# Reordering the start-up of a pipelined LSTM (early transposes, weight splits, first projections) and simplifying the sync engine's chunk loads and stores

A Trainium2 kernel in raw Bass, reviewed for correctness before it was run.

## The reference

~~~python
import numpy as np
import jax
import jax.numpy as jnp
def _softmax(x, axis=-1):
    return jax.nn.softmax(x, axis=axis)
def _gelu(x):
    return jax.nn.gelu(x, approximate=True)
def _silu(x):
    return jax.nn.silu(x)
def _sigmoid(x):
    return jax.nn.sigmoid(x)
def _layernorm(x, axis=-1, eps=1e-05):
    m = jnp.mean(x, axis=axis, keepdims=True)
    v = jnp.var(x, axis=axis, keepdims=True)
    return (x - m) / jnp.sqrt(v + eps)
def _scatter_add(tgt, idx, src, axis=0):
    return tgt.at[idx].add(src)
def _segment_sum(src, seg, n):
    return jax.ops.segment_sum(src, seg, n)
kernel_name = 'mk_cond_resid_d1_seqx_r2_45fdf4'
def setup_inputs(seed: int=0):
    np.random.seed(seed)
    _w = jnp.asarray
    def _rec_inputs():
        import jax
        import jax.numpy as jnp
        _rk = jax.random.key(seed)
        x = -0.000125 + 0.9999 * jax.random.normal(jax.random.fold_in(_rk, 1), (32, 512, 512), jnp.float32)
        _lenS = 512 - jax.random.randint(jax.random.fold_in(_rk, 7), (32,), 0, max(1, 512 // 4) + 1, jnp.int32)
        _lenS2 = 512 - jax.random.randint(jax.random.fold_in(_rk, 8), (32,), 0, max(1, 512 // 4) + 1, jnp.int32)
        cond_1024 = -0.00493535 + 1.00056 * jax.random.normal(jax.random.fold_in(_rk, 11), (32, 512), jnp.float32)
        return (x, cond_1024)
    x, cond_1024 = _rec_inputs()
    def _L0_cond_setup():
        import jax, jax.numpy as jnp
        import numpy as np
        import math
        N, T, D, H = (64, 256, 512, 512)
        key = jax.random.key(seed)
        k1, k2, k3, k4 = jax.random.split(key, 4)
        x = jax.random.normal(k1, (N, T, D), dtype=jnp.float32)
        h0 = jax.random.normal(k2, (N, H), dtype=jnp.float32)
        Wx = jax.random.normal(k3, (D, 4 * H), dtype=jnp.float32) / math.sqrt(D)
        Wh = jax.random.normal(k4, (H, 4 * H), dtype=jnp.float32) / math.sqrt(H)
        b = jnp.zeros((4 * H,), dtype=jnp.float32)
        return {'x': x, 'h0': h0, 'Wx': Wx, 'Wh': Wh, 'b': b}
    _L0_cond_all = _L0_cond_setup()
    _L0_cond_in = {k: v for k, v in _L0_cond_all.items() if k in ('Wx', 'Wh', 'b')}
    del _L0_cond_all
    return {'x': x, 'cond_1024': cond_1024, 'L0_cond_Wx': _L0_cond_in['Wx'], 'L0_cond_Wh': _L0_cond_in['Wh'], 'L0_cond_b': _L0_cond_in['b']}
def reference(x, cond_1024, L0_cond_Wx, L0_cond_Wh, L0_cond_b):
    import jax
    import jax.numpy as jnp
    def _L0_cond_ref(x, h0, Wx, Wh, b):
        import jax, jax.numpy as jnp
        import numpy as np
        import math
        N, T, D, H = (64, 256, 512, 512)
        Hdim = h0.shape[1]
        c0 = jnp.zeros_like(h0)
        xW = jnp.einsum('ntd,dk->tnk', x, Wx) + b
        def step(carry, xw_t):
            prev_h, prev_c = carry
            a = xw_t + prev_h @ Wh
            i = jax.nn.sigmoid(a[:, :Hdim])
            f = jax.nn.sigmoid(a[:, Hdim:2 * Hdim])
            o = jax.nn.sigmoid(a[:, 2 * Hdim:3 * Hdim])
            g = jnp.tanh(a[:, 3 * Hdim:])
            next_c = f * prev_c + i * g
            next_h = o * jnp.tanh(next_c)
            return ((next_h, next_c), next_h)
        _, hs = jax.lax.scan(step, (h0, c0), xW)
        return jnp.transpose(hs, (1, 0, 2))
    x = x + _L0_cond_ref(x, cond_1024, L0_cond_Wx, L0_cond_Wh, L0_cond_b)
    return x
_drawn_inputs = setup_inputs
def setup_inputs(seed=0):
    import zlib
    import numpy as np
    out = dict(_drawn_inputs(seed))
    spreads = {'L0_cond_b': (0.0, 0.1)}
    factors = {}
    for name, (base, spread) in spreads.items():
        noise = np.random.default_rng([zlib.crc32(name.encode()), seed]).standard_normal(out[name].shape)
        drawn = base * np.exp(spread * noise) if base else spread * noise
        out[name] = jnp.asarray(drawn.astype(out[name].dtype))
    for name, factor in factors.items():
        out[name] = (out[name] * factor).astype(out[name].dtype)
    return out
~~~

## The kernel before

This version failed with a data race:

~~~text
RaceCondition: Single-core race (core 0)
READ(xT) without proper synchronization with prior op WRITE(xT) which is Activation instruction #27, but this READ is only synchronized with Activation instructions through #25.
Prior Instruction I-2216 : ACT Activation wait:S[xT_in_psum]>=9 out=[dt.float16@xT_set:[[2048, 128], [128, 8], [1, 32]]] in=[dt.float16@xT_ps0_set:[[256, 128], [1, 256]], 0, 1, 0] func=ActivationFunctionType.Copy  update:S[xT_ready]++1
Current Instruction I-475 :  PE Matmult wait:S[xT_ready]>=4 out=[dt.float32@xw_ps0_set:[[512, 128], [1, 512]]] in=[dt.float16@w_hi_set:[[16384, 128], [1, 512]], dt.float16@xT_set:[[2048, 128], [1, 128]]] start_tensor_calc=True stop_tensor_calc=False tile_size=(128, 128) tile_position=(0, 0) 
~~~

~~~python
from contextlib import ExitStack
import concourse.bass as bass
from concourse import mybir
ALU = mybir.AluOpType
ACT = mybir.ActivationFunctionType
F32 = mybir.dt.float32
F16 = mybir.dt.float16
P = 128
GATES = 4
WSCALE = 64.0
BODY = 8
SLOTS = 4
ITEM_AHEAD = 6
XT_AHEAD = 10
SPLIT_AHEAD = 11
HEAD = 10
def lstm_residual(nc, x, h0, w_x, w_h, bias, out):
    N, T, D = x.shape
    H = h0.shape[1]
    J = D // P
    assert D == H and J * N == P and w_x.shape[1] == GATES * H
    G = GATES * P
    GROUP = P // N
    assert GROUP == J and BODY == 2 * GROUP
    RING = BODY * SLOTS
    CHUNKS = T // BODY
    TAIL = 2 * BODY
    assert T % BODY == 0 and T >= 2 * RING and SPLIT_AHEAD < TAIL
    X_DMA = 16 * J
    MOVE_DMA = 16 * GROUP
    UNSCALE = 1.0 / WSCALE
    x_v = [x[:, :, j * P:(j + 1) * P] for j in range(J)]
    out_v = [out[:, :, j * P:(j + 1) * P] for j in range(J)]
    w_v = [w[k * P:(k + 1) * P, :] for w in (w_x, w_h) for k in range(J)]
    with ExitStack() as ctx:
        def sb(name, shape, dt):
            return ctx.enter_context(nc.sbuf_tensor(name, shape, dt))
        def psum(name, shape, dt):
            return ctx.enter_context(nc.psum_tensor(name, shape, dt))
        def sem(name):
            return ctx.enter_context(nc.semaphore(name))
        w_hi = sb("w_hi", [P, 2, J, J, G], F16)
        w_lo = sb("w_lo", [P, 2, J, J, G], F16)
        w_raw = sb("w_raw", [P, J, GATES * H], F32)
        bias_raw = sb("bias_raw", [P, J, G], F32)
        bias_sc = sb("bias_sc", [P, J, G], F32)
        ident = sb("ident", [P, P], F16)
        x_ring = sb("x_ring", [P, RING * P], F32)
        h0_raw = sb("h0_raw", [P, P], F32)
        x_parts = sb("x_parts", [P, 2, 2, P], F16)
        xT = sb("xT", [P, 2, 2, J, GROUP, N], F16)
        xw_stage = sb("xw_stage", [P, 2, G], F32)
        xw = sb("xw", [P, 2, GROUP, G], F32)
        h_hi = sb("h_hi", [P, P], F16)
        h_lo = sb("h_lo", [P, P], F16)
        h_full = sb("h_full", [P, P], F32)
        hT_hi = sb("hT_hi", [P, P], F16)
        hT_lo = sb("hT_lo", [P, P], F16)
        i_f = sb("i_f", [P, 2 * P], F32)
        o_gate = sb("o_gate", [P, P], F32)
        g_c = sb("g_c", [P, 2 * P], F32)
        prods = sb("prods", [P, 2 * P], F32)
        tanh_c = sb("tanh_c", [P, P], F32)
        gates = [psum(f"gates{p}", [P, G], F32) for p in range(2)]
        xw_ps = [psum(f"xw_ps{p}", [P, G], F32) for p in range(2)]
        xT_ps = [psum(f"xT_ps{p}", [P, 2 * P], F16) for p in range(2)]
        hT_hi_ps = psum("hT_hi_ps", [P, P], F16)
        hT_lo_ps = psum("hT_lo_ps", [P, P], F16)
        w_loaded = [sem(f"w_loaded{n}") for n in range(2 * J)]
        bias_loaded = sem("bias_loaded")
        h0_loaded = sem("h0_loaded")
        ident_zeroed = sem("ident_zeroed")
        ident_ready = sem("ident_ready")
        w_hi_ready = sem("w_hi_ready")
        w_lo_ready = sem("w_lo_ready")
        bias_ready = sem("bias_ready")
        banks_open = sem("banks_open")
        c_zeroed = sem("c_zeroed")
        x_loaded = sem("x_loaded")
        out_stored = sem("out_stored")
        x_hi_ready = sem("x_hi_ready")
        x_lo_ready = sem("x_lo_ready")
        xT_in_psum = sem("xT_in_psum")
        xT_ready = sem("xT_ready")
        xw_in_psum = sem("xw_in_psum")
        xw_staged = sem("xw_staged")
        xw_moved = [sem(f"xw_moved{p}") for p in range(2)]
        seeded = sem("seeded")
        gates_ready = sem("gates_ready")
        ifg_ready = sem("ifg_ready")
        o_ready = sem("o_ready")
        prods_ready = sem("prods_ready")
        c_ready = sem("c_ready")
        tanh_c_ready = sem("tanh_c_ready")
        h_hi_ready = sem("h_hi_ready")
        h_full_ready = sem("h_full_ready")
        h_lo_ready = sem("h_lo_ready")
        hT_hi_in_psum = sem("hT_hi_in_psum")
        hT_lo_in_psum = sem("hT_lo_in_psum")
        hT_hi_ready = sem("hT_hi_ready")
        hT_lo_ready = sem("hT_lo_ready")
        out_ready = sem("out_ready")
        block = ctx.enter_context(nc.Block())
        def steps(eng, step):
            with eng.Fori(0, T - TAIL, BODY) as t0:
                for s in range(BODY):
                    step(t0 + s, s, TAIL)
            for t in range(T - TAIL, T):
                step(t, t % BODY, T - 1 - t)
        @block.sync
        def _(sp):
            def in_ring(j, slot):
                rows = x_ring[j * N:(j + 1) * N, bass.ds(slot * (BODY * P), BODY * P)]
                return rows.rearrange("n (t f) -> n t f", f=P)
            def load(c, slot):
                for j in range(J):
                    sp.dma_start(in_ring(j, slot), x_v[j][:, bass.ds(c * BODY, BODY), :]).then_inc(x_loaded, 16)
            def store(c, slot):
                for j in range(J):
                    sp.dma_start(out_v[j][:, bass.ds(c * BODY, BODY), :], in_ring(j, slot)).then_inc(out_stored, 16)
            def move(m, m8):
                j, group = m8 % GROUP, m8 // GROUP
                sp.wait_ge(xw_staged, m + 1)
                for r in range(GROUP):
                    sp.dma_start(xw[j * N:(j + 1) * N, group, r, :],
                                 xw_stage[r * N:(r + 1) * N, m8 % 2, :]).then_inc(xw_moved[m8 % 2], 16)
            def chunk(c, first=False, moves=BODY, loads=True):
                slot = (c + (SLOTS - 1)) % SLOTS
                if not isinstance(c, int):
                    slot = sp.snap(slot, min_val=0, max_val=SLOTS - 1)
                for s in range(BODY):
                    if s < moves:
                        move(c * BODY + s + ITEM_AHEAD, (s + ITEM_AHEAD) % BODY)
                    if s == 3 and not first:
                        sp.wait_ge(out_ready, c * BODY)
                        store(c - 1, slot)
                    if s == 6 and loads:
                        if not first:
                            sp.wait_ge(out_stored, c * X_DMA)
                        sp.wait_ge(x_loaded, (c + (SLOTS - 1)) * X_DMA)
                        load(c + (SLOTS - 1), slot)
            load(0, 0)
            for k in range(J):
                sp.dma_start(w_raw[:, k, :], w_v[k]).then_inc(w_loaded[k], 16)
            sp.wait_ge(x_loaded, X_DMA)
            load(1, 1)
            for k in range(J):
                sp.wait_ge(w_lo_ready, k + 1)
                sp.dma_start(w_raw[:, k, :], w_v[J + k]).then_inc(w_loaded[J + k], 16)
            sp.wait_ge(x_loaded, 2 * X_DMA)
            load(2, 2)
            for m in range(ITEM_AHEAD):
                move(m, m)
            chunk(0, first=True)
            with sp.Fori(1, CHUNKS - (SLOTS - 1)) as c:
                chunk(c)
            for c in range(CHUNKS - (SLOTS - 1), CHUNKS - 1):
                chunk(c, loads=False)
            chunk(CHUNKS - 1, moves=BODY - ITEM_AHEAD, loads=False)
            sp.wait_ge(out_ready, T)
            store(CHUNKS - 1, (CHUNKS - 1) % SLOTS)
            sp.wait_ge(out_stored, CHUNKS * X_DMA)
        @block.gpsimd
        def _(pool):
            for j in range(J):
                pool.dma_start(h0_raw[j * N:(j + 1) * N, :], h0[:, j * P:(j + 1) * P]).then_inc(h0_loaded, 16)
            for j in range(J):
                src = bias.rearrange("(o g f) -> o g f", o=1, g=GATES)[:, :, j * P:(j + 1) * P]
                pool.dma_start(bias_raw[:, j, :].rearrange("p (g f) -> p g f", g=GATES),
                               src.broadcast_to([P, GATES, P])).then_inc(bias_loaded, 16)
            nc.gpsimd.memset(ident[:, :], 0.0).then_inc(ident_zeroed, 1)
            pool.wait_ge(ident_zeroed, 1)
            nc.gpsimd.affine_select(out=ident[:, :], in_=ident[:, :], compare_op=ALU.not_equal, fill=1.0,
                                    base=0, pattern=[[-1, P]], channel_multiplier=1).then_inc(ident_ready, 1)
        @block.tensor
        def _(pe):
            def recur(parity, k, stationary, w, last=False):
                for j in range(J):
                    mm = nc.tensor.matmul(gates[parity][j * N:(j + 1) * N, :], stationary[:, k * N:(k + 1) * N],
                                          w[:, 1, k, j, :], start=False, stop=last, skip_group_check=True)
                return mm
            def project(m8, some):
                j, group = m8 % GROUP, m8 // GROUP
                products = [(k, 0, w_hi) for k in range(J)] + [(k, 0, w_lo) for k in range(J)] \
                    + [(k, 1, w_hi) for k in range(J)]
                for n in range(len(products))[some]:
                    k, part, w = products[n]
                    mm = nc.tensor.matmul(xw_ps[m8 % 2][:, :],
                                          xT[:, group, part, k, :, :].rearrange("f r n -> f (r n)"),
                                          w[:, 0, k, j, :], start=(n == 0), stop=(n == len(products) - 1))
                return mm
            def transpose_x(t, s):
                pe.wait_ge(x_lo_ready, t + 1)
                to = xT_ps[s % 2]
                nc.tensor.transpose(to[:, 0:P], x_parts[:, s % 2, 0, :], ident[:, :])
                nc.tensor.transpose(to[:, P:2 * P], x_parts[:, s % 2, 1, :], ident[:, :]).then_inc(xT_in_psum, 1)
            def transpose_h(ready, part, to, done, count):
                pe.wait_ge(ready, count)
                nc.tensor.transpose(to[:, :], part[:, :], ident[:, :]).then_inc(done, 1)
            def step(t, s, left):
                now = t + 1 if isinstance(t, int) else pe.snap(t + 1)
                pe.wait_ge(seeded, now)
                pe.wait_ge(hT_hi_ready, now)
                for k in range(J):
                    recur(s % 2, k, hT_hi, w_hi)
                for k in range(J):
                    recur(s % 2, k, hT_hi, w_lo)
                pe.wait_ge(hT_lo_ready, now)
                for k in range(J):
                    mm = recur(s % 2, k, hT_lo, w_hi, last=(k == J - 1))
                mm.then_inc(gates_ready, 1)
                m8 = (s + ITEM_AHEAD) % BODY
                if left >= XT_AHEAD:
                    transpose_x(t + XT_AHEAD, s + XT_AHEAD)
                if left >= ITEM_AHEAD:
                    if m8 % GROUP == 0:
                        pe.wait_ge(xT_ready, t + (ITEM_AHEAD + GROUP))
                    project(m8, slice(0, HEAD))
                if left:
                    transpose_h(h_hi_ready, h_hi, hT_hi_ps, hT_hi_in_psum, t + 2)
                if left >= ITEM_AHEAD:
                    project(m8, slice(HEAD, None)).then_inc(xw_in_psum, 1)
                if left:
                    transpose_h(h_lo_ready, h_lo, hT_lo_ps, hT_lo_in_psum, t + 2)
            pe.wait_ge(ident_ready, 1)
            transpose_h(h_hi_ready, h_hi, hT_hi_ps, hT_hi_in_psum, 1)
            transpose_h(h_lo_ready, h_lo, hT_lo_ps, hT_lo_in_psum, 1)
            for t in range(XT_AHEAD):
                if t >= 2:
                    pe.wait_ge(xT_ready, t - 1)
                transpose_x(t, t)
            pe.wait_ge(w_hi_ready, 1)
            for p in range(2):
                mm = nc.tensor.matmul(gates[p][:, :], ident[:, :], w_hi[:, 0, 0, 0, :], start=True, stop=True)
            mm.then_inc(banks_open, 1)
            pe.wait_ge(w_lo_ready, J)
            for m in range(ITEM_AHEAD):
                if m % GROUP == 0:
                    pe.wait_ge(xT_ready, min(m + GROUP, XT_AHEAD))
                if m >= 2:
                    pe.wait_ge(xw_staged, m - 1)
                project(m, slice(None)).then_inc(xw_in_psum, 1)
            pe.wait_ge(w_lo_ready, 2 * J)
            steps(pe, step)
        @block.scalar
        def _(act):
            def seed(t, s):
                if s % GROUP == 0:
                    for p in range(2):
                        act.wait_ge(xw_moved[p], (t + GROUP) * (MOVE_DMA // 2))
                nc.scalar.activation(gates[s % 2][:, :], xw[:, s // GROUP, s % GROUP, :],
                                     ACT.Copy).then_inc(seeded, 1)
            def evacuate_x(t, s):
                act.wait_ge(xT_in_psum, t + 1)
                nc.scalar.activation(xT[:, s // GROUP, :, :, s % GROUP, :],
                                     xT_ps[s % 2][:, :].rearrange("f (a j n) -> f a j n", a=2, j=J),
                                     ACT.Copy).then_inc(xT_ready, 1)
            def evacuate_h(count):
                act.wait_ge(hT_hi_in_psum, count)
                nc.scalar.activation(hT_hi[:, :], hT_hi_ps[:, :], ACT.Copy).then_inc(hT_hi_ready, 1)
            def step(t, s, left):
                act.wait_ge(gates_ready, t + 1)
                bank = gates[s % 2]
                nc.scalar.activation(g_c[:, 0:P], bank[:, 3 * P:4 * P], ACT.Tanh, scale=UNSCALE)
                nc.scalar.activation(i_f[:, :], bank[:, 0:2 * P], ACT.Sigmoid,
                                     scale=UNSCALE).then_inc(ifg_ready, 1)
                nc.scalar.activation(o_gate[:, :], bank[:, 2 * P:3 * P], ACT.Sigmoid,
                                     scale=UNSCALE).then_inc(o_ready, 1)
                act.wait_ge(c_ready, t + 1)
                nc.scalar.activation(tanh_c[:, :], g_c[:, P:2 * P], ACT.Tanh).then_inc(tanh_c_ready, 1)
                if left:
                    evacuate_h(t + 2)
                if left >= 2:
                    seed(t + 2, (s + 2) % BODY)
                if left >= XT_AHEAD:
                    evacuate_x(t + XT_AHEAD, (s + XT_AHEAD) % BODY)
            def split_hi(n):
                act.wait_ge(w_loaded[n], 16)
                src = w_raw[:, n % J, :].rearrange("p (g j f) -> p j g f", g=GATES, j=J)
                dst = w_hi[:, n // J, n % J, :, :].rearrange("p j (g f) -> p j g f", g=GATES)
                for j in range(J):
                    a = nc.scalar.activation(dst[:, j, :, :], src[:, j, :, :], ACT.Copy, scale=WSCALE)
                a.then_inc(w_hi_ready, 1)
            act.preload_act_table_set("sigmoid_and_others")
            evacuate_h(1)
            for t in range(BODY):
                evacuate_x(t, t)
            for n in range(J):
                split_hi(n)
            act.wait_ge(bias_loaded, 16 * J)
            nc.scalar.activation(bias_sc[:, :, :], bias_raw[:, :, :], ACT.Copy, scale=WSCALE).then_inc(bias_ready, 1)
            for t in range(BODY, XT_AHEAD):
                evacuate_x(t, t % BODY)
            for n in range(J, 2 * J):
                split_hi(n)
            act.wait_ge(banks_open, 1)
            seed(0, 0)
            seed(1, 1)
            steps(act, step)
        @block.vector
        def _(dve):
            def in_ring(t):
                return x_ring[:, bass.ds((t % RING) * P, P)]
            def split_x(t, s):
                nc.vector.tensor_copy(x_parts[:, s % 2, 0, :], in_ring(t)).then_inc(x_hi_ready, 1)
                dve.wait_ge(x_hi_ready, t + 1)
                nc.vector.tensor_tensor(x_parts[:, s % 2, 1, :], in_ring(t), x_parts[:, s % 2, 0, :],
                                        ALU.subtract).then_inc(x_lo_ready, 1)
            def stage(m, m8):
                dve.wait_ge(xw_in_psum, m + 1)
                if not isinstance(m, int) or m >= 2:
                    dve.wait_ge(xw_moved[m8 % 2], (m - m8 % 2) * (MOVE_DMA // 2))
                nc.vector.tensor_tensor(xw_stage[:, m8 % 2, :], xw_ps[m8 % 2][:, :], bias_sc[:, m8 % GROUP, :],
                                        ALU.add).then_inc(xw_staged, 1)
            def evacuate_h(count):
                dve.wait_ge(hT_lo_in_psum, count)
                nc.vector.tensor_copy(hT_lo[:, :], hT_lo_ps[:, :]).then_inc(hT_lo_ready, 1)
            def step(t, s, left):
                dve.wait_ge(ifg_ready, t + 1)
                nc.vector.tensor_tensor(prods[:, :], i_f[:, :], g_c[:, :], ALU.mult).then_inc(prods_ready, 1)
                dve.wait_ge(prods_ready, t + 1)
                nc.vector.tensor_tensor(g_c[:, P:2 * P], prods[:, 0:P], prods[:, P:2 * P],
                                        ALU.add).then_inc(c_ready, 1)
                dve.wait_ge(o_ready, t + 1)
                dve.wait_ge(tanh_c_ready, t + 1)
                if left:
                    nc.vector.tensor_tensor(h_hi[:, :], o_gate[:, :], tanh_c[:, :],
                                            ALU.mult).then_inc(h_hi_ready, 1)
                nc.vector.tensor_tensor(h_full[:, :], o_gate[:, :], tanh_c[:, :],
                                        ALU.mult).then_inc(h_full_ready, 1)
                dve.wait_ge(h_full_ready, t + 1)
                if left:
                    dve.wait_ge(h_hi_ready, t + 2)
                    nc.vector.tensor_tensor(h_lo[:, :], h_full[:, :], h_hi[:, :],
                                            ALU.subtract).then_inc(h_lo_ready, 1)
                    evacuate_h(t + 2)
                if left >= ITEM_AHEAD:
                    stage(t + ITEM_AHEAD, (s + ITEM_AHEAD) % BODY)
                if left >= SPLIT_AHEAD:
                    if (s + SPLIT_AHEAD) % BODY == 0:
                        dve.wait_ge(x_loaded, (t + (SPLIT_AHEAD + BODY)) * (X_DMA // BODY))
                    split_x(t + SPLIT_AHEAD, s + SPLIT_AHEAD)
                nc.vector.tensor_tensor(in_ring(t), in_ring(t), h_full[:, :], ALU.add).then_inc(out_ready, 1)
            def split_lo(n):
                dve.wait_ge(w_hi_ready, n + 1)
                src = w_raw[:, n % J, :].rearrange("p (g j f) -> p j g f", g=GATES, j=J)
                hi = w_hi[:, n // J, n % J, :, :].rearrange("p j (g f) -> p j g f", g=GATES)
                lo = w_lo[:, n // J, n % J, :, :].rearrange("p j (g f) -> p j g f", g=GATES)
                for j in range(J):
                    v = nc.vector.scalar_tensor_tensor(out=lo[:, j, :, :], in0=src[:, j, :, :], scalar=WSCALE,
                                                       in1=hi[:, j, :, :], op0=ALU.mult, op1=ALU.subtract)
                v.then_inc(w_lo_ready, 1)
            def split_prologue(t):
                if t >= 2:
                    dve.wait_ge(xT_in_psum, t - 1)
                split_x(t, t)
            nc.vector.memset(g_c[:, P:2 * P], 0.0).then_inc(c_zeroed, 1)
            dve.wait_ge(h0_loaded, 16 * J)
            nc.vector.tensor_copy(h_hi[:, :], h0_raw[:, :]).then_inc(h_hi_ready, 1)
            dve.wait_ge(h_hi_ready, 1)
            nc.vector.tensor_tensor(h_lo[:, :], h0_raw[:, :], h_hi[:, :], ALU.subtract).then_inc(h_lo_ready, 1)
            evacuate_h(1)
            dve.wait_ge(x_loaded, X_DMA)
            for t in range(BODY):
                split_prologue(t)
            for n in range(J):
                split_lo(n)
            dve.wait_ge(x_loaded, 2 * X_DMA)
            for t in range(BODY, SPLIT_AHEAD):
                split_prologue(t)
            dve.wait_ge(bias_ready, 1)
            for m in range(ITEM_AHEAD):
                stage(m, m)
                if m < J:
                    split_lo(J + m)
            dve.wait_ge(c_zeroed, 1)
            steps(dve, step)
_INS = ['x', 'cond_1024', 'L0_cond_Wx', 'L0_cond_Wh', 'L0_cond_b']
def kernel(**inputs):
    import numpy as _np
    import concourse.bacc as _bacc
    from concourse import mybir as _mybir
    from concourse.bass_utils import run_bass_kernel_spmd as _run
    nc = _bacc.Bacc("TRN2", target_bir_lowering=False, num_devices=1)
    arrays, args = {}, []
    for name in _INS:
        a = _np.ascontiguousarray(inputs[name])
        arrays[f"in_{name}_dram"] = a
        args.append(nc.dram_tensor(f"in_{name}_dram", a.shape, _mybir.dt.from_np(a.dtype), kind="ExternalInput").ap())
    o = nc.dram_tensor("out_0_dram", inputs['x'].shape, _mybir.dt.float32, kind="ExternalOutput").ap()
    lstm_residual(nc, *args, o)
    r = _run(nc, [arrays], core_ids=[0])
    return r.results[0]["out_0_dram"]
~~~

## The change

The kernel runs a 512-step LSTM with residual on hand-placed semaphores, projecting x in groups of four timesteps ahead of the recurrence. This version holds back the ninth and tenth x transposes until the projections that read the first xT buffer have been issued. To make that order feasible it moves two recurrent-weight splits ahead of those evacuations on ScalarE and moves the eleventh x split behind the first six stagings on VectorE. The sync engine now snaps its slot and time offsets once per chunk and drops an `x_loaded` wait that the pipeline already implies.

~~~diff
--- before.py
+++ after.py
@@ -111,45 +111,45 @@
         def _(sp):
             def in_ring(j, slot):
                 rows = x_ring[j * N:(j + 1) * N, bass.ds(slot * (BODY * P), BODY * P)]
                 return rows.rearrange("n (t f) -> n t f", f=P)
-            def load(c, slot):
+            def load(slot, t0):
                 for j in range(J):
-                    sp.dma_start(in_ring(j, slot), x_v[j][:, bass.ds(c * BODY, BODY), :]).then_inc(x_loaded, 16)
-            def store(c, slot):
+                    sp.dma_start(in_ring(j, slot), x_v[j][:, bass.ds(t0, BODY), :]).then_inc(x_loaded, 16)
+            def store(slot, t0):
                 for j in range(J):
-                    sp.dma_start(out_v[j][:, bass.ds(c * BODY, BODY), :], in_ring(j, slot)).then_inc(out_stored, 16)
+                    sp.dma_start(out_v[j][:, bass.ds(t0, BODY), :], in_ring(j, slot)).then_inc(out_stored, 16)
             def move(m, m8):
                 j, group = m8 % GROUP, m8 // GROUP
                 sp.wait_ge(xw_staged, m + 1)
                 for r in range(GROUP):
                     sp.dma_start(xw[j * N:(j + 1) * N, group, r, :],
                                  xw_stage[r * N:(r + 1) * N, m8 % 2, :]).then_inc(xw_moved[m8 % 2], 16)
             def chunk(c, first=False, moves=BODY, loads=True):
                 slot = (c + (SLOTS - 1)) % SLOTS
+                t_in, t_out = (c + (SLOTS - 1)) * BODY, (c - 1) * BODY
                 if not isinstance(c, int):
-                    slot = sp.snap(slot, min_val=0, max_val=SLOTS - 1)
+                    slot, t_in, t_out = sp.snap(slot), sp.snap(t_in), sp.snap(t_out)
                 for s in range(BODY):
                     if s < moves:
                         move(c * BODY + s + ITEM_AHEAD, (s + ITEM_AHEAD) % BODY)
                     if s == 3 and not first:
                         sp.wait_ge(out_ready, c * BODY)
-                        store(c - 1, slot)
+                        store(slot, t_out)
                     if s == 6 and loads:
                         if not first:
                             sp.wait_ge(out_stored, c * X_DMA)
-                        sp.wait_ge(x_loaded, (c + (SLOTS - 1)) * X_DMA)
-                        load(c + (SLOTS - 1), slot)
+                        load(slot, t_in)
             load(0, 0)
             for k in range(J):
                 sp.dma_start(w_raw[:, k, :], w_v[k]).then_inc(w_loaded[k], 16)
             sp.wait_ge(x_loaded, X_DMA)
-            load(1, 1)
+            load(1, BODY)
             for k in range(J):
                 sp.wait_ge(w_lo_ready, k + 1)
                 sp.dma_start(w_raw[:, k, :], w_v[J + k]).then_inc(w_loaded[J + k], 16)
             sp.wait_ge(x_loaded, 2 * X_DMA)
-            load(2, 2)
+            load(2, 2 * BODY)
             for m in range(ITEM_AHEAD):
                 move(m, m)
             chunk(0, first=True)
             with sp.Fori(1, CHUNKS - (SLOTS - 1)) as c:
@@ -157,9 +157,9 @@
             for c in range(CHUNKS - (SLOTS - 1), CHUNKS - 1):
                 chunk(c, loads=False)
             chunk(CHUNKS - 1, moves=BODY - ITEM_AHEAD, loads=False)
             sp.wait_ge(out_ready, T)
-            store(CHUNKS - 1, (CHUNKS - 1) % SLOTS)
+            store((CHUNKS - 1) % SLOTS, T - BODY)
             sp.wait_ge(out_stored, CHUNKS * X_DMA)
         @block.gpsimd
         def _(pool):
             for j in range(J):
@@ -224,23 +224,27 @@
                     transpose_h(h_lo_ready, h_lo, hT_lo_ps, hT_lo_in_psum, t + 2)
             pe.wait_ge(ident_ready, 1)
             transpose_h(h_hi_ready, h_hi, hT_hi_ps, hT_hi_in_psum, 1)
             transpose_h(h_lo_ready, h_lo, hT_lo_ps, hT_lo_in_psum, 1)
-            for t in range(XT_AHEAD):
+            def first_transpose(t):
                 if t >= 2:
                     pe.wait_ge(xT_ready, t - 1)
                 transpose_x(t, t)
+            for t in range(2 * GROUP):
+                first_transpose(t)
             pe.wait_ge(w_hi_ready, 1)
             for p in range(2):
                 mm = nc.tensor.matmul(gates[p][:, :], ident[:, :], w_hi[:, 0, 0, 0, :], start=True, stop=True)
             mm.then_inc(banks_open, 1)
             pe.wait_ge(w_lo_ready, J)
             for m in range(ITEM_AHEAD):
                 if m % GROUP == 0:
-                    pe.wait_ge(xT_ready, min(m + GROUP, XT_AHEAD))
+                    pe.wait_ge(xT_ready, m + GROUP)
                 if m >= 2:
                     pe.wait_ge(xw_staged, m - 1)
                 project(m, slice(None)).then_inc(xw_in_psum, 1)
+                if m + 1 >= GROUP and m + 1 + GROUP < XT_AHEAD:
+                    first_transpose(m + 1 + GROUP)
             pe.wait_ge(w_lo_ready, 2 * J)
             steps(pe, step)
         @block.scalar
         def _(act):
@@ -288,11 +292,13 @@
             for n in range(J):
                 split_hi(n)
             act.wait_ge(bias_loaded, 16 * J)
             nc.scalar.activation(bias_sc[:, :, :], bias_raw[:, :, :], ACT.Copy, scale=WSCALE).then_inc(bias_ready, 1)
+            split_hi(J)
+            split_hi(J + 1)
             for t in range(BODY, XT_AHEAD):
                 evacuate_x(t, t % BODY)
-            for n in range(J, 2 * J):
+            for n in range(J + 2, 2 * J):
                 split_hi(n)
             act.wait_ge(banks_open, 1)
             seed(0, 0)
             seed(1, 1)
@@ -365,15 +371,17 @@
                 split_prologue(t)
             for n in range(J):
                 split_lo(n)
             dve.wait_ge(x_loaded, 2 * X_DMA)
-            for t in range(BODY, SPLIT_AHEAD):
+            for t in range(BODY, XT_AHEAD):
                 split_prologue(t)
             dve.wait_ge(bias_ready, 1)
             for m in range(ITEM_AHEAD):
                 stage(m, m)
                 if m < J:
                     split_lo(J + m)
+            for t in range(XT_AHEAD, SPLIT_AHEAD):
+                split_prologue(t)
             dve.wait_ge(c_zeroed, 1)
             steps(dve, step)
 _INS = ['x', 'cond_1024', 'L0_cond_Wx', 'L0_cond_Wh', 'L0_cond_b']
 def kernel(**inputs):
~~~

## The check

The check is the build for the chip, then a run in the instruction-level simulator with its race detector on. The run must end, and the outputs must be finite and agree with the reference within bounds. The ways it can end:

A. it passes
B. a data race: two accesses to the same memory (SBUF, PSUM or DRAM) that nothing orders, a PSUM bank conflict among them
C. a semaphore race: a wait that different increments can meet, or an increment or clear that is not ordered with a wait and can change what the wait sees
D. deadlock or hang: instructions wait on each other for ever, whether the build finds the cycle, the simulator stops, or the run times out
E. NaN or inf turns up in an output or on the way
F. wrong values: finite, but they differ from the reference by more than the check allows
G. a read of memory that was never written or still holds another tile's data, or an access out of bounds
H. the build refuses the kernel: no space, an operand or instruction that the hardware rules do not allow, or a check of the builder such as low-precision accumulation
I. the chip stops the program with an error

## The review, before the run

Sizes: N=32, J=GROUP=4, BODY=8, T=512, 64 chunks, `X_DMA`=64, `MOVE_DMA`=64.

**xT, the buffer that raced.** Evacuations 8 and 9 overwrite group 0, which items 0..3 read. PE now transposes 0..7 first, then calls `first_transpose(m + 1 + GROUP)` after item 3 (t=8) and after item 4 (t=9). ACT's `wait_ge(xT_in_psum, t + 1)` for t=8 therefore follows every read by items 0..3. In the loop, transpose t+10 follows item t+5 on PE. The old occupant of its buffer was last read by an item no later than t+5, so this is closed.

**xT_ps and x_parts.** Transposes 8 and 9 wait for `xT_ready` 7 and 8. Transpose 10 needs evacuation 8, and `seeded >= 1` follows it in ACT order. Later steps get the same from `hT_hi_ready >= t+1`. Split 10 waits `xT_in_psum >= 9`. Split 11 follows `ifg_ready >= 1`, which is after transpose 9.

**xw_ps at the prologue/loop seam.** Item 6 rewrites bank 0, so it needs stage(4). `w_lo_ready >= 8` only proves stage(3), and `seeded` only proves four stagings. What closes it is that step 0 runs `transpose_x(10)` before the projection. That waits `x_lo_ready >= 11`, and split 10 now sits after stage(5) on DVE. Item 7 follows DVE step 0 through `hT_lo_ready >= 2`.

**Deadlock in the new prologue.**
- Item 3 needs `xw_staged >= 2`, hence split_lo(4), hence split_hi(4), which ACT now runs before evacuation 8.
- Item 4 needs stage(2), hence split_lo(5), hence split_hi(5), also moved early. It also needs move 0, which SP reaches after `w_lo_ready` 4.
- Transpose 9 follows item 4, so ACT passes evacuation 9 and runs split_hi(6) and split_hi(7).
- Those release split_lo(6), stage(3), item 5, then stages 4 and 5 and split 10. There is no cycle.

**Dropped `x_loaded` wait.** Load c+3 is issued at s==6, after `move(8c+12)` has waited `xw_staged >= 8c+13`. That staging is DVE step 8c+6. Step 8c+5 already waited `x_loaded >= (c+3)*64`, so load c+2 has landed and no increments mix. Chunk 0 works the same way: 192 at step 5, load 3 after step 6. Loads 1 and 2 keep their explicit waits.

**x_ring reuse.** The store waits `out_ready >= 8c`. The reload of that slot waits `out_stored >= 64c`. Slot (c+3)%4 equals (c-1)%4. `t_in` peaks at 63*8=504, `t_out` starts at 0, and the last store uses T-BODY=504.

**xw, xw_stage and xw_moved.** stage(m) waits for move m-2, so only one move per parity is ever in flight. Seeding at t=4 needs 256 on each semaphore, which is exactly items 0..7. Move 8 overwrites group 0 only after stage(8) at DVE step 2, which follows seed(3) through `ifg_ready >= 3`.

**Recurrence buffers.** hT_hi and hT_lo are rewritten after `gates_ready`, so all their matmul reads are finished. o_gate and h_full are protected through h_lo, its transpose and the next `gates_ready`. gates[t%2] is reseeded after ACT has read it.

**PSUM bits.** `start=True` matmuls open both gate banks before `banks_open`. The later ScalarE seeds leave the written bits alone, as the Trainium skill's PSUM page states, so `start=False` accumulates onto them.

**Tail counts.** Splits, transposes, items and seeds all stop at index 511. `hT_hi_ready` reaches 512, as the last PE step needs. `out_ready` reaches 512.

**Numerics.** Hi/lo fp16 products with weights scaled by 64 and fp32 accumulation leave small error. Every buffer is written before it is read.

**Least trusted place.** `sp.snap(slot), sp.snap(t_in), sp.snap(t_out)` carry no explicit bounds and feed DMA slices. DVE already slices with an unsnapped `(t % RING) * P` that built, and PE already snaps without bounds. The loop-wide orderings that rely on transitive waits come next. The earlier race report counted PE as synchronized through ACT #25, the last split_hi(3) activation. PE learns of that only through DVE, so the detector follows such chains.

Chances: A 80%, B 6%, C 3%, D 2%, E 1%, F 2%, G 1%, H 4%, I 1%.
Forecast: A

## The result

The version passed the check.

## Why

The earlier run fixes the main point. The failed write waited `S[xT_in_psum]>=9`, which is the evacuation of timestep 8. The read it met was a matmul waiting `S[xT_ready]>=4`, which is `project` for item 0. In that version PE issued all ten transposes before any projection. ACT could therefore put timestep 8 into group 0 of `xT` while items 0..3 still had to read timesteps 0..3 there.

**xT.** PE now runs `for t in range(2 * GROUP)` first, then `first_transpose(m + 1 + GROUP)` after items 3 and 4. Evacuation 8 waits on `xT_in_psum`, and the transpose that raises it to 9 stands behind the projections of items 0..3 in PE order. In the loop, transpose t+10 follows item t+5, and the buffer it leads to was last read by an item no later than t+5.

**The start-up order on ACT.** Holding back transpose 8 makes evacuation 8 depend on item 3. Item 3 waits for `xw_staged` to reach 2, so it needs stage(1), which follows `split_lo(4)` on DVE, which waits for `split_hi(4)`. Transpose 9 likewise needs stage(2), `split_lo(5)` and `split_hi(5)`. The lines `split_hi(J)` and `split_hi(J + 1)` now stand before those evacuations. With `split_hi(J + 1)` or both left behind, ACT would wait on PE, PE on DVE and DVE on ACT for ever (not run). Two are enough: `split_hi(6)` is first needed ahead of stage(3), for item 5, and transpose 9 is issued before item 5.

**The start-up order on DVE.** Split 10 waits `xT_in_psum` 9, hence transpose 8. Left before the stagings, it would block stage(0) and stage(1), which item 3 needs: a second cycle (not run). Its move also orders the seam into the loop. Item 6 rewrites `xw_ps` bank 0, which stage(4) reads. `w_lo_ready` at 8 proves only stage(3). Step 0 runs `transpose_x(t + XT_AHEAD, s + XT_AHEAD)` before the projection, and that waits `x_lo_ready` 11, raised by split 10 after stage(5).

**The dropped `x_loaded` wait.** Load c+3 is issued at s==6, after a move that waits `xw_staged` 8c+13. That staging is in DVE step 8c+6. Step 8c+5 already waited for (8c+24)*8 = 64(c+3), so every earlier load has landed and increments of two loads cannot mix. The margin of this chain is one position: at s==5 the move waits for a staging that comes before that `x_loaded` wait in the same DVE step, so the move would no longer prove that wait (not run).

**Ring reuse.** The load keeps `sp.wait_ge(out_stored, c * X_DMA)`, and the store keeps `sp.wait_ge(out_ready, c * BODY)`. The snapped `t_in` ends at 504, and the snapped `t_out` at 472.

The pass shows that these orders satisfy the detector together. It does not show which chain the detector used for each pair. Nor does it show whether the seam at item 6 would have been reported in the earlier version, whose printed report names one race. No run separates the snap change from the rest.

## On a chip

The Trainium skill's PSUM page says that two engines in one bank and quadrant at once raise an error and spoil data; the code keeps the eight PSUM tensors apart by name, but their bank placement is not shown. Its ScalarE page says sigmoid and tanh are table approximations, and no chip run shows how their error adds up over 512 recurrent steps.

## The review in hindsight

The forecast was right. The deciding step was to treat the delayed transposes as new dependencies and walk them: "Item 3 needs `xw_staged >= 2`, hence split_lo(4), hence split_hi(4), which ACT now runs before evacuation 8." The list that holds it closed the deadlock question, and the paragraph on xT closed the reported race.

The seam check was equally useful. It rejected `w_lo_ready >= 8` and `seeded` as too weak, with numbers, before finding the split that now follows stage(5). The dropped wait was replaced by a counted chain instead of being accepted on sight.

The reading of the earlier report also holds. Counting `evacuate_h(1)` as ACT #1 puts the eight evacuations at #2 to #9, the sixteen split activations at #10 to #25, the bias at #26 and evacuation 8 at #27. PE's only direct wait on the splits was `w_hi_ready` 1, so #25 was reached through DVE.

One gap remains: the review did not address whether the smaller PSUM tensors could share a bank, though bank conflicts belong to the check.

## What to carry to other kernels

When a producer is held back to stop an early overwrite, list, on each engine, every instruction queued behind one that waits on it, and check that none of them feeds, directly or through others, the work that the producer now waits for. The race here came from running ten timesteps into a buffer that holds eight before its first readers were issued. When a wait is removed as implied, find the other engine's wait that implies it and count its value at that exact loop position. Check the last prologue item against the first loop item separately.
